# A change to a kernel

A Trainium2 kernel in raw Bass. Each change is traced through the code before it is run; then its result is given, and at the end why.

## The inputs

The reference program's inputs, by name, type and shape:

~~~text
x: float32 [4, 128, 128]
ctx_1024: float32 [4, 2048, 128]
mask_Bx1xSxS2_ik1: int32 [4, 1, 128, 2048]
L0_xattn_ln_g: float32 [128]
L0_xattn_ln_b: float32 [128]
L0_xattn_w_in: float32 [1024, 128]
L0_xattn_wp_w1: float32 [128, 256]
L0_xattn_wp_b1: float32 [128]
L0_xattn_wp_ln_g: float32 [128]
L0_xattn_wp_ln_b: float32 [128]
L0_xattn_wp_w2: float32 [3, 128]
L0_xattn_wp_b2: float32 [3]
L0_xattn_w_out: float32 [128, 1024]
L0_xattn_b_out: float32 [128]
L0_attn_Wq: float32 [128, 128]
L0_attn_bq: float32 [128]
L0_attn_Wk: float32 [128, 128]
L0_attn_bk: float32 [128]
L0_attn_Wv: float32 [128, 128]
L0_attn_bv: float32 [128]
L0_attn_Wo: float32 [128, 128]
L0_attn_bo: float32 [128]
L0_ffn_router_w: float32 [8, 128]
L0_ffn_w1: float32 [8, 512, 128]
L0_ffn_w2: float32 [8, 128, 512]
L1_xattn_W_fc: float32 [128, 128]
L1_xattn_b_fc: float32 [128]
L1_attn_Wq: float32 [128, 128]
L1_attn_Wv: float32 [128, 128]
L1_attn_q_norm_w: float32 [16, 8]
L1_attn_v_norm_w: float32 [16, 8]
L1_ffn_router_w: float32 [128, 8]
L1_ffn_router_b: float32 [8]
L1_ffn_w1: float32 [8, 128, 1024]
L1_ffn_w2: float32 [8, 512, 128]
~~~

## The kernel

This version passes the check below. Parts that the changes do not touch are left out, as marked.

~~~python
from contextlib import ExitStack
import concourse.bass as bass
from concourse import mybir
ALU = mybir.AluOpType
ACT = mybir.ActivationFunctionType
AX = mybir.AxisListType
F32 = mybir.dt.float32
F32R = mybir.dt.float32r
BF16 = mybir.dt.bfloat16
I32 = mybir.dt.int32
P = 128
EPS = 1e-5
RMS_EPS = 1e-8
# ... lines 14 to 27 stand in the diff
}
START_AT = {
    "pool": {"vaug": 1},
    "act": {"a_ev": 1, "e0_T0": 1, "e0_T1": 1, "e0_h": 1},
    "dve": {"t_ev": 1, "e0_add0": 1, "e0_add1": 1, "e1_add0": 1, "e1_add1": 1, "e1_h": 1, "ct_lo": 1, "smx": 1,
            "orow": 1},
    "pe": {"a_ps": 4, "e0_y0": 1, "e0_y1": 1, "e1_y0": 1, "e1_y1": 1, "ct_ps": 1,
           "st_unit0": 1, "st_unit1": 1, "st_unit2": 1, "st_unit3": 1},
}
class Chain:
    def __init__(self, eng, sem):
        self.eng, self.sem, self.base, self.n = eng, sem, 0, 0
    def __call__(self, ins):
        self.n += 1
        ins.then_inc(self.sem, 1)
        self.eng.wait_ge(self.sem, self.base + self.n)
    def loop(self, i, per):
        self.start = self.base + self.n
        self.base, self.n, self.per = i * per + self.start, 0, per
    def end_loop(self, count):
        assert self.n == self.per, self.n
        self.base, self.n = self.start + count * self.per, 0
def perceiver_two_layers(nc, T, out):
    x_d, ctx_d, mask_d = T["x"], T["ctx_1024"], T["mask_Bx1xSxS2_ik1"]
    B, S, D = x_d.shape
    S2 = ctx_d.shape[1]
    assert S == P and D == P
    H = T["L0_xattn_w_in"].shape[0] // D
    KT = S2 // P
    NQ = 4
    QUADS = KT // NQ
    NH = T["L1_attn_q_norm_w"].shape[0]
    HD = D // NH
    G = 4
    HG = NH // G
    VC = HD + 1
# ... lines 64 to 67 left out
    with ctx_stack as stack:
# ... lines 69 to 84 left out
        def at(name, value=1):
            if name in once:
                who, n = once[name]
                return sem(who + "_once"), n
            return sem(name), value + start_at.get(name, 0)
        def mark(name):
            if name not in once:
                return sem(name)
            who, n = once[name]
            given[who] += 1
            assert given[who] == n, (name, n, given[who])
            return sem(who + "_once")
        PS = stack.enter_context(nc.psum_tensor("banks", [P, 8, 512], F32))
# ... lines 98 to 121 left out
        xs = sb("xs", [P, B, D])
        xn = sb("xn", [P, B, D])
# ... lines 124 to 131 left out
        kp = sb("kp", [P, G, S2], F32R)
# ... lines 133 to 158 left out
        kp_f = kp[:, :, :].rearrange("p g n -> p (g n)")
# ... lines 160 to 231 left out
        ytmp = xn[:, :, :].rearrange("p b d -> p (b d)")
# ... lines 233 to 235 left out
        WF = 2 * FC * P
# ... lines 237 to 239 left out
        x5_lo = kp_f[:, 4 * WF + B * S:4 * WF + 2 * B * S]
# ... lines 241 to 253 left out
        junk = [view([512]), xn[:, :, :].rearrange("p b d -> p (b d)")]
# ... lines 255 to 257 left out
        qpack = view([G * B, P])
        qTall = view([G * B, S])
        nm = view([P])
# ... lines 261 to 324 left out
        def _(sp):
# ... lines 326 to 336 left out
            sp.dma_start(xs[:, :, :], x_d.rearrange("b s d -> s b d")).then_inc(mark("x_in"), 16)
# ... lines 338 to 380 left out
            def build_blocks(g):
                for j in range(HG):
                    for t, src in enumerate((ctxT_hi, ctxT_hi, ctxT_lo)):
                        r = 32 * j + 2 + HD * t
                        k0 = (HG * g + j) * HD
                        sp.dma_start(kp[r:r + HD, g, :].bitcast(F32), src[k0:k0 + HD, :].bitcast(F32)) \
                            .then_inc(mark("kp%d" % g), 16)
# ... lines 388 to 394 left out
            sp.wait_ge(*at("kp_ones"))
# ... lines 396 to 425 left out
            sp.wait_ge(*at("x6"))
            sp.dma_start(out.rearrange("b s d -> s b d"), xs[:, :, :]).then_inc(mark("out"), 16)
            sp.wait_ge(*at("out", 16))
        @block.gpsimd
        def _(pool):
# ... lines 431 to 445 left out
            ch(pool.affine_select(out=headmask[:, :], in_=headmask[:, :], compare_op=ALU.is_ge, fill=0.0,
                                  base=0, pattern=[[-HD, NH]], channel_multiplier=1))
            ch(pool.affine_select(out=headmask[:, :], in_=headmask[:, :], compare_op=ALU.is_ge, fill=0.0,
                                  base=HD - 1, pattern=[[HD, NH]], channel_multiplier=-1))
            for j in range(HG):
                ch(pool.memset(groupmask[32 * j:32 * j + 32, j:j + 1], 1.0))
            pool.iota(lastfirst[:, :], pattern=[[-1, E]], base=E, channel_multiplier=0,
                      allow_small_or_imprecise_dtypes=True)
            ch(pool.iota(gauss[:, :], pattern=[[1, S]], base=-(S // 2), channel_multiplier=0,
                         allow_small_or_imprecise_dtypes=True))
            pool.tensor_copy(identb[:, :], ident[:, :]).then_inc(mark("consts"), 1)
            pool.memset(vaug[:, :, :, 0:HG * VC].bitcast(F32), 1.0)
            ch(pool.memset(vaug[:, :, :, HG * VC:2 * HG * VC].bitcast(F32), 0.0))
            def rstd_of(name):
                pool.wait_ge(*at(name + "_var"))
                pool.tensor_tensor(rstd[:, :], vpe[:, :], neghalf[:, 0:B], ALU.pow) \
                    .then_inc(mark(name + "_rstd"), 1)
            pool.wait_ge(*at("gain_in", 32))
            with pool.Fori(0, B) as b:
                ch.loop(b, QUADS)
                for c in range(QUADS):
                    pool.wait_ge(*at("k_row", b * QUADS + (c + 1)))
                    xq = X[:, c * NQ:(c + 1) * NQ, :]
                    ch(pool.tensor_tensor(xq, xq, bc(rows[:, G_:G_ + 1, :], [P, NQ, D]), ALU.mult))
                    pool.tensor_tensor(xq, xq, bc(rows[:, B_:B_ + 1, :], [P, NQ, D]), ALU.add) \
                        .then_inc(mark("k_x"), 1)
                ch.end_loop(B)
            rstd_of("ln0")
            rstd_of("ln0b")
            pool.wait_ge(*at("q_mean"))
            for b in range(B):
                pool.wait_ge(*at("fq", b + 1))
                if b >= 2:
                    pool.wait_ge(*at("cov_b", b - 1))
                pool.tensor_tensor(qc[:, b % 2, :].rearrange("p (h d) -> p h d", h=H),
                                   fq[:, b, :].rearrange("p (h d) -> p h d", h=H),
                                   bc(q1[:, b * H:(b + 1) * H].unsqueeze(2), [P, H, D]), ALU.subtract) \
                    .then_inc(mark("qc"), 1)
# ... lines 484 to 494 stand in the diff
                hi, lo = (vaug[:, g, :, a * HG * VC:(a + 1) * HG * VC]
                          .rearrange("p t (j c) -> p t j c", j=HG)[:, :, :, 0:HD] for a in range(2))
                return src, hi, lo
            def values_hi(g):
                src, hi, lo = parts(g)
                ch(pool.tensor_tensor(hi, src, bc(ones[:, 0:1].unsqueeze(2).unsqueeze(3), [P, KT, HG, HD]),
                                      ALU.mult))
            def values_lo(g):
                src, hi, lo = parts(g)
                pool.tensor_tensor(lo, src, hi.bitcast(F32), ALU.subtract).then_inc(mark("vaug"), 1)
            def unit(b, g):
                cur = not (static(b) and b == B - 1 and g == G)
                if not cur:
                    return
                N0 = (b * G + g) * (KT // 2)
                for t in range(KT // 2):
                    half = slice(HG * S, 2 * HG * S)
                    pool.wait_ge(*at("phi", N0 + t + 1))
                    pool.tensor_tensor(p_lo[:, t % 2, half], pexp[:, t % 2, half],
                                       p_hi[:, t % 2, half].bitcast(F32), ALU.subtract) \
                        .then_inc(mark("plo_pool"), 1)
                    if not static(b) and t == 5:
                        if g == 1:
                            pool.wait_ge(*at("cx2", (b + 1) * (16 * QUADS) + 16 * QUADS))
                        pool.wait_ge(*at("orow", b * G + g))
                        values_hi(g - 1)
                    if not static(b) and t == 6:
                        values_lo(g - 1)
            pool.wait_ge(*at("cx2", 16 * QUADS))
            for g in range(G):
# ... lines 525 to 531 stand in the diff
            pool.wait_ge(*at("q1_T"))
            for b in range(1, B):
                if b >= 2:
                    pool.wait_ge(*at("s1_ps", b - 1))
                head_blocks(pool, b).then_inc(mark("qbd"), 1)
            rstd_of("ln5")
        @block.scalar
        def _(act):
            start(act, "act")
            def copy(dst, src, wait, value, done):
                act.wait_ge(*at(wait, value))
                act.activation(dst, src, ACT.Copy).then_inc(mark(done), 1)
            for k in range(2):
                copy(wT[:, 4 * k:4 * k + 4, :], PS[:, k, :].rearrange("p (a n) -> p a n", a=4),
                     "wT_ps", k + 1, "wT")
            def rows_sd(G1):
                act.wait_ge(*at("k_var", G1 + 1))
                act.activation(krstd[:, :], kvpe[:, :], ACT.Sqrt).then_inc(mark("k_sd"), 1)
            def xt(G1, c1):
                act.wait_ge(*at("xt_ps", G1 + 1))
                act.activation(XT_hi[:, c1 % 2, :], PS[:, 0, :], ACT.Copy).then_inc(mark("xt"), 1)
            def squares(b, c, j):
                t = c * NQ + j
                act.wait_ge(*at("f_ps", b * KT + (t + 1)))
                if not (isinstance(b, int) and t < 2):
                    act.wait_ge(*at("ssum", b * KT + (t - 1)))
                act.activation(sq[:, j % 2, :], PS[:, 1 + 2 * (j % 2):3 + 2 * (j % 2), :]
                               .rearrange("p a n -> p (a n)"), ACT.Square).then_inc(mark("sq"), 1)
            def step(b, c, prev, cur, nxt):
                G0 = b * QUADS + c
                if cur:
                    squares(b, c, 0)
                    squares(b, c, 1)
# ... lines 565 to 585 left out
            for k in range(2, 7):
                m = min(4, NW - 4 * k)
                copy(wT[:, 4 * k:4 * k + m, :], PS[:, k % 2, 0:m * P].rearrange("p (a n) -> p a n", a=m),
                     "wT_ps", k + 1, "wT")
            copy(xnT[:, :], PS[:, 2, :], "xq_T_ps", 1, "xq_T")
# ... lines 591 to 599 left out
            for h in range(H):
                copy(fqT[:, h, :], PS[:, h % 2, :], "fqT_ps", h + 1, "fqT")
            copy(comb[:, 0:4, :], PS[:, 4, :].rearrange("p (a n) -> p a n", a=4), "comb_ps", 1, "comb")
            copy(comb[:, 4:8, :], PS[:, 5, :].rearrange("p (a n) -> p a n", a=4), "comb_ps", 1, "comb")
# ... lines 604 to 608 left out
            for h in range(5):
                copy(fqT[:, h, :], PS[:, Z_BANKS[h % 3], :], "zt_ps", h + 1, "zt")
            act.wait_ge(*at("wp_logit"))
            act.activation(sm8[:, 8:11], sm8[:, 4:7], ACT.Exp).then_inc(mark("wp_exp"), 1)
            for h in range(5, H):
                copy(fqT[:, h, :], PS[:, Z_BANKS[h % 3], :], "zt_ps", h + 1, "zt")
            def mask_turned(b):
                for n in (2 * b, 2 * b + 1):
                    copy(maskT[:, 8 * n:8 * n + 8, :],
                         PS[:, 6 + n % 2, :].bitcast(BF16).rearrange("p (a n) -> p a n", a=8),
                         "maskT_ps", n + 1, "maskT")
            def key_hi(b, n):
                if n == 0 and not static(b):
                    for g in range(G):
                        act.wait_ge(*at("kp%d" % g, b * (16 * 3 * HG)))
                act.wait_ge(*at("ct_ps", b * QUADS + (n + 1)))
                act.activation(ctxT_hi[:, n * NQ * P:(n + 1) * NQ * P], PS[:, key_bank(b, n), :], ACT.Copy) \
                    .then_inc(mark("ct_hi"), 1)
            act.wait_ge(*at("gauss_sq"))
            act.activation(gauss[:, :], gauss[:, :], ACT.Exp, scale=-0.5).then_inc(mark("gauss"), 1)
            copy(xnT[:, :], PS[:, 0, :], "ln1_T_ps", 1, "ln1_T")
            mask_turned(0)
            mask_turned(1)
            act.wait_ge(*at("sc_max"))
            act.activation(sc[:, :, :], sc[:, :, :], ACT.Exp).then_inc(mark("sc_exp"), 1)
            mask_turned(2)
            copy(pT[:, :], PS[:, 0, :], "pT_ps", 1, "pT")
            copy(oT[:, :], PS[:, 1, :], "oT_ps", 1, "oT")
            mask_turned(3)
            key_hi(0, 0)
            key_hi(0, 1)
            copy(xnT[:, :], PS[:, 0, :], "ln2_T_ps", 1, "ln2_T")
            act.wait_ge(*at("r0_max"))
            act.activation(pr[:, :, :], lg[:, :, :], ACT.Exp).then_inc(mark("r0_exp"), 1)
            key_hi(0, 2)
            key_hi(0, 3)
            act.activation(warm[:, 0:1], ones[:, 0:1], ACT.Gelu)
            def step0(i, p):
                e, par = i * 2 + p, p % 2
                if not stage(i, p)[0]:
                    return
                act.wait_ge(*at("e0_y%d" % par, i + p // 2))
                act.wait_ge(*at("e0_T_ps", e * 2 + 1))
                act.activation(w1T[:, par, :], PS[:, 0, :], ACT.Copy).then_inc(mark("e0_T%d" % par), 1)
                act.wait_ge(*at("e0_T_ps", e * 2 + 2))
                act.activation(w2T[:, par, :], PS[:, 1, :], ACT.Copy).then_inc(mark("e0_T%d" % par), 1)
                for c in range(FC):
                    act.wait_ge(*at("e0_h_ps", e * FC + (c + 1)))
# ... lines 657 to 664 stand in the diff
            def unit(b, g):
                U = b * G + g
                cur = not (static(b) and b == B - 1 and g == G)
                prev = not (static(b) and g == 0)
                for t in range(KT // 2):
                    N = U * (KT // 2) + t
                    if cur:
                        act.wait_ge(*at("st_ps", N + 1))
                        if not (static(N) and N < 2):
                            act.wait_ge(*at("plo_dve", N - 1))
                            act.wait_ge(*at("plo_pool", N - 1))
                        act.activation(pexp[:, t % 2, :], PS[:, 2 * (t % 2):2 * (t % 2) + 2, :]
                                       .rearrange("p a n -> p (a n)"), ACT.Exp, scale=float(D) ** -0.5) \
                            .then_inc(mark("pexp"), 1)
                        act.wait_ge(*at("pexp", N + 1))
                        if not (static(N) and N < 2):
                            act.wait_ge(*at("pv", N - 1))
                        act.activation(p_hi[:, t % 2, :], pexp[:, t % 2, :], ACT.Copy).then_inc(mark("phi"), 1)
                    if not static(b) and (g, t) in KEYS:
                        key_hi(b + 1, KEYS[g, t])
                    if prev and t == 2:
                        act.wait_ge(*at("pv", U * (KT // 2)))
                        act.activation(o_t[0:2 * HG * VC, :], PS[0:2 * HG * VC, 6 + (g - 1) % 2, :], ACT.Copy) \
                            .then_inc(mark("o_t"), 1)
            phase_c(act, unit)
            copy(oT[:, :], PS[:, 0, :], "xo_T_ps", 1, "xo_T")
            copy(xT1[:, :], PS[:, 0, :], "ln4_T_ps", 1, "ln4_T")
            for bank, name, dst in ((1, "rms_q_ps", t1r), (2, "rms_v_ps", v1r)):
                act.wait_ge(*at(name))
                act.activation(dst[:, :, :].rearrange("p b d -> p (b d)"), PS[:, bank, :], ACT.Square) \
                    .then_inc(mark("rms_sq"), 1)
            act.wait_ge(*at("rms_ms"))
            act.activation(q_rms[:, :], q_ms[:, :], ACT.Sqrt).then_inc(mark("rms_sd"), 1)
            copy(qT1[:, :], PS[:, 3, :], "q1_T_ps", 1, "q1_T")
# ... lines 699 to 707 left out
            copy(xnT[:, :], PS[:, 0, :], "ln5_T_ps", 1, "ln5_T")
            act.wait_ge(*at("ln5_T"))
            act.activation(x5_hi, xnT[:, :], ACT.Copy).then_inc(mark("x5_hi"), 1)
            act.wait_ge(*at("r1_max"))
# ... lines 712 to 725 left out
        def _(dve):
# ... lines 727 to 736 left out
            def layer_norm(src, dst, name, beside=None):
                layer_norm_stats(src, name)
                if beside:
                    beside()
                dve.wait_ge(*at(name + "_rstd"))
                for b in range(B):
                    ins = dve.tensor_scalar(dst[:, b, :], src[:, b, :], mv[:, b, 0:1], rstd[:, b:b + 1],
                                            ALU.subtract, ALU.mult)
                ins.then_inc(mark(name), 1)
                dve.wait_ge(*at(name))
            def queries_normed():
                dve.wait_ge(*at("x_in", 16))
                layer_norm(xs, xn, "ln0")
                layer_norm_stats(xn, "ln0b")
            def queries_scaled():
                dve.wait_ge(*at("ln0b_rstd"))
                dve.wait_ge(*at("gain_in", 32))
                for b in range(B):
                    ins = dve.tensor_scalar(xn[:, b, :], xn[:, b, :], mv[:, b, 0:1], rstd[:, b:b + 1],
                                            ALU.subtract, ALU.mult)
                ch(ins)
                ch(dve.tensor_tensor(xn[:, :, :], xn[:, :, :], bc(rows[:, G_:G_ + 1, :], [P, B, D]), ALU.mult))
                dve.tensor_tensor(xn[:, :, :], xn[:, :, :], bc(rows[:, B_:B_ + 1, :], [P, B, D]), ALU.add) \
# ... lines 760 to 770 left out
            def norm_rows(b, c):
                dve.wait_ge(*at("k_sd", b * QUADS + (c + 1)))
                ch(dve.reciprocal(krstd[:, :], krstd[:, :]))
                for j in range(NQ):
                    t = c % QUADS * NQ + j
                    ins = dve.tensor_scalar(X[:, t, :], cx[:, t, :], kmv[:, j, 0:1], krstd[:, j:j + 1],
                                            ALU.subtract, ALU.mult)
                ins.then_inc(mark("k_row"), 1)
            def turned_lo(b, c):
                dve.wait_ge(*at("xt", b * QUADS + c + 1))
                dve.tensor_tensor(XT_lo[:, c % 2, :], PS[:, 0, :], XT_hi[:, c % 2, :].bitcast(F32), ALU.subtract) \
# ... lines 782 to 868 left out
            dve.tensor_tensor(wbar_lo, wbar[:, :], wbar_hi.bitcast(F32), ALU.subtract)
            dve.wait_ge(*at("w_hi"))
            dve.tensor_tensor(w_lo, wT[:, W_IN:W_IN + H, :].rearrange("p h d -> p (h d)"), w_hi.bitcast(F32),
                              ALU.subtract).then_inc(mark("wbar_lo"), 1)
# ... lines 873 to 889 left out
            ch(dve.tensor_tensor(q2[:, :], qss[:, :], q2[:, :], ALU.subtract))
# ... lines 891 to 927 left out
            dve.wait_ge(*at("wp_rstd"))
            ch(dve.tensor_scalar(h8[:, 1, :], h8[:, 0, :], h8m[:, 0:1], h8r[:, 0:1], ALU.subtract, ALU.mult))
# ... lines 930 to 937 left out
            dve.tensor_scalar(sm8[:, 4:7], sm8[:, 4:7], sm8[:, 7:8], None, ALU.subtract) \
# ... lines 939 to 962 left out
            ch(dve.tensor_tensor(xs[:, :, :], xs[:, :, :], bc(rows[:, BOUT:BOUT + 1, :], [P, B, D]), ALU.add))
            dve.wait_ge(*at("out0_ps", H))
            for b in range(B):
                ins = dve.tensor_tensor(xs[:, b, :], xs[:, b, :], PS[:, [0, 1, 4, 5][b], 0:D], ALU.add)
# ... lines 967 to 972 left out
            def key_lo(b, n):
                dve.wait_ge(*at("ct_hi", b * QUADS + (n + 1)))
                dve.tensor_tensor(ctxT_lo[:, n * NQ * P:(n + 1) * NQ * P], PS[:, key_bank(b, n), :],
                                  ctxT_hi[:, n * NQ * P:(n + 1) * NQ * P].bitcast(F32), ALU.subtract) \
                    .then_inc(mark("ct_lo"), 1)
            layer_norm(xs, xn, "ln1", lambda: mask_numbers(0))
# ... lines 979 to 992 left out
            dve.tensor_tensor(sc[:, :, :], sc[:, :, :], bc(s4[:, :].unsqueeze(2), [P, B, S]), ALU.subtract) \
# ... lines 994 to 999 left out
            def add_rows(bank, bias, done):
                ch(dve.tensor_tensor(xs[:, :, :], xs[:, :, :], bc(rows[:, bias:bias + 1, :], [P, B, D]), ALU.add))
                dve.wait_ge(*at(done))
                ch(dve.tensor_tensor(xs[:, :, :], xs[:, :, :], PS[:, bank, :].rearrange("p (b d) -> p b d", b=B),
# ... lines 1004 to 1012 left out
            def router_softmax(name, bias):
# ... lines 1014 to 1019 left out
                ch(dve.tensor_reduce(out=s4[:, :], in_=lg[:, :, :], axis=AX.X, op=ALU.max))
                dve.tensor_tensor(lg[:, :, :], lg[:, :, :], bc(s4[:, :].unsqueeze(2), [P, B, E]), ALU.subtract) \
                    .then_inc(mark(name + "_max"), 1)
                dve.wait_ge(*at(name + "_exp"))
                ch(dve.tensor_reduce(out=s4[:, :], in_=pr[:, :, :], axis=AX.X, op=ALU.add))
                ch(dve.reciprocal(r4[:, :], s4[:, :]))
                ch(dve.tensor_tensor(pr[:, :, :], pr[:, :, :], bc(r4[:, :].unsqueeze(2), [P, B, E]), ALU.mult))
            layer_norm(xs, xn, "ln2")
            key_lo(0, 0)
            key_lo(0, 1)
            router_softmax("r0", None)
            best(pr[:, :, :], oh[:, :, :])
            ch(dve.scalar_tensor_tensor(lg[:, :, :], oh[:, :, :], -4.0, pr[:, :, :], ALU.mult, ALU.add))
            best(lg[:, :, :], oh2[:, :, :])
            ch(dve.tensor_tensor(oh[:, :, :], oh[:, :, :], oh2[:, :, :], ALU.add))
            ch(dve.tensor_tensor(wgt[:, :, :], oh[:, :, :].rearrange("p b e -> p e b"),
                                 pr[:, :, :].rearrange("p b e -> p e b"), ALU.mult))
            key_lo(0, 2)
            key_lo(0, 3)
            def combine(e, par, n, layer):
                dve.wait_ge(*at("e%d_y%d" % (layer, par), n))
                ch(dve.tensor_tensor(ytmp[:, :].rearrange("p (b d) -> p b d", b=B),
                                     PS[:, 6 + par, :].rearrange("p (b d) -> p b d", b=B),
                                     bc(wgt[:, bass.ds(e, 1), :].rearrange("p a b -> p (a b)").unsqueeze(2),
                                        [P, B, D]), ALU.mult))
                dve.tensor_tensor(acc[:, :], acc[:, :], ytmp[:, :], ALU.add) \
                    .then_inc(mark("e%d_add%d" % (layer, par)), 1)
                dve.wait_ge(*at("e%d_add%d" % (layer, par), n))
            ch(dve.memset(acc[:, :], 0.0))
            def step0(i, p):
                if stage(i, p)[1]:
                    combine(i * 2 + (p - 1), (p + 1) % 2, i + (p + 1) // 2, 0)
            experts(dve, step0, ch)
# ... lines 1053 to 1071 stand in the diff
                                  bc(qTall[:, bass.ds(n_dyn, 1), :], [P, HG, S]), bm, ALU.mult) \
                    .then_inc(mark("qp1"), 1)
            def chunk_max(mask, C0, c):
                dve.wait_ge(*at("smx_ps", C0 + (c + 1)))
                if not (static(C0) and C0 + c < 2):
                    dve.wait_ge(*at("smx", C0 + c - 1))
                k0 = c % HC * 512
                dve.memset(gate[:, 1 + c % 2:2 + c % 2], 0.0)
                dve.tensor_tensor_reduce(out=junk[c % 2], in0=PS[:, 4 + c % 2, :], in1=mask[:, k0:k0 + 512],
                                         scale=1.0, scalar=LOWEST, op0=ALU.add, op1=ALU.max,
                                         accum_out=mx[:, c:c + 1]).then_inc(mark("smx"), 1)
            def q_max(U1):
                dve.wait_ge(*at("smx", U1 * HC * HG))
                nv = nm[:, :].rearrange("p (j r) -> p j r", j=HG)
                ch(dve.tensor_reduce(out=nmax[:, :], in_=mx[:, :].rearrange("p (j a) -> p j a", a=HC),
                                     axis=AX.X, op=ALU.max, negate=True))
                ch(dve.tensor_copy(nv[:, :, 0].bitcast(F32R), nmax[:, :]))
                dve.tensor_tensor(nv[:, :, 1], nmax[:, :], nv[:, :, 0], ALU.subtract).then_inc(mark("nm"), 1)
            def q_shift(n_dyn, U1, par):
                dve.wait_ge(*at("nmT_ps", U1))
                ch(dve.tensor_tensor(qs2[:, :], PS[:, 4, 0:P],
                                     qTall[:, bass.ds(n_dyn, 1), :].rearrange("p a n -> p (a n)"), ALU.add))
                dve.tensor_tensor(qp2[:, par, :].rearrange("p (j q) -> p j q", j=HG),
                                  bc(qs2[:, :].unsqueeze(1), [P, HG, S]), bm, ALU.mult).then_inc(mark("qp2"), 1)
            def finish_unit(b, g):
                dve.wait_ge(*at("o_t_ps", b * G + g + 1))
                R = 2 * HG * VC + VC
                hi, lo = (PS[:, 6 + g % 2, a * HG * VC:a * HG * VC + (HG - 1) * R + VC + (R - VC)]
                          .rearrange("p (j r) -> p j r", r=R)[:, :, 0:VC] for a in range(2))
                ch(dve.tensor_copy(osum[:, :, :], hi))
                ch(dve.tensor_tensor(osum[:, :, :], lo, osum[:, :, :], ALU.add))
                ch(dve.reciprocal(rec4[:, :], osum[:, :, HD]))
                dve.tensor_tensor(orow[:, bass.ds(b, 1), g * HG * HD:(g + 1) * HG * HD]
# ... lines 1105 to 1115 stand in the diff
            def rest(b, g, t):
                dve.wait_ge(*at("phi", (b * G + g) * (KT // 2) + t + 1))
                dve.tensor_tensor(p_lo[:, t % 2, 0:HG * S], pexp[:, t % 2, 0:HG * S],
                                  p_hi[:, t % 2, 0:HG * S].bitcast(F32), ALU.subtract).then_inc(mark("plo_dve"), 1)
            def unit(b, g):
                U = b * G + g
                cur = not (static(b) and b == B - 1 and g == G)
                prev = not (static(b) and g == 0)
                follow = cur and not (static(b) and b == B - 1 and g == G - 1)
                c = 0
                for t in range(KT // 2):
                    if prev and t == 0:
                        rest(b, g - 1, KT // 2 - 1)
                    if follow:
                        for k in range(CHUNKS[t]):
                            chunk_max(mnow if (g + 1) % G else mnext, (U + 1) * HC * HG, c)
                            c += 1
                            if cur and k == 0 and t > 0:
                                rest(b, g, t - 1)
                    if cur and t > 0 and not (follow and CHUNKS[t]):
                        rest(b, g, t - 1)
                    if not static(b) and (g, t) in KEYS:
                        key_lo(b + 1, KEYS[g, t])
                    if t == 5 and not (static(b) and b == B - 1 and g + 2 >= G):
                        q_blocks(U + 2, g % 2)
                    if follow and t == 6:
                        q_max(U + 2)
                    if follow and t == 7:
                        q_shift(U + 1, U + 2, (g + 1) % 2)
                    if prev and t == 4:
                        finish_unit(b, g - 1)
                    if not static(b) and t == 3 and g in (1, 3):
# ... lines 1148 to 1151 left out
            layer_norm(xs, xn, "ln4")
            for n, src in enumerate((t1r, v1r)):
                dve.wait_ge(*at("rms_sq", n + 1))
                ins = dve.tensor_reduce(out=q_ms[:, n * B * NH:(n + 1) * B * NH],
                                        in_=src[:, :, :].rearrange("p b (h d) -> p (b h) d", d=HD),
                                        axis=AX.X, op=ALU.add)
            ch(ins)
            dve.tensor_scalar(q_ms[:, :], q_ms[:, :], 1.0 / HD, RMS_EPS, ALU.mult, ALU.add) \
                .then_inc(mark("rms_ms"), 1)
            dve.wait_ge(*at("rms_sd"))
            ch(dve.reciprocal(q_rms[:, :], q_rms[:, :]))
            for n, (name, dst, wrow) in enumerate((("rms_q", q1r, QW), ("rms_v", v1r, VW))):
                ch(dve.tensor_tensor(dst[:, :, :].rearrange("p b (h d) -> p (b h) d", d=HD),
                                     PS[:, 1 + n, :].rearrange("p (h d) -> p h d", d=HD),
                                     bc(q_rms[:, n * B * NH:(n + 1) * B * NH].unsqueeze(2), [P, B * NH, HD]),
# ... lines 1167 to 1172 left out
            head_blocks(dve, 0).then_inc(mark("qbd0"), 1)
# ... lines 1174 to 1197 left out
            ch(dve.tensor_tensor(xs[:, :, :], xs[:, :, :], PS[:, 0, :].rearrange("p (b d) -> p b d", b=B), ALU.add))
            def wide_rest(i, p):
# ... lines 1200 to 1203 left out
                dve.tensor_tensor(wide_lo[:, p % 2, :], wide1[:, p % 2, :], wide_hi[:, p % 2, :].bitcast(F32),
                                  ALU.subtract).then_inc(mark("e1_lo"), 1)
            layer_norm(xs, xn, "ln5", lambda: wide_rest(0, 0))
            dve.wait_ge(*at("x5_hi"))
            dve.tensor_tensor(x5_lo, xnT[:, :], x5_hi.bitcast(F32), ALU.subtract).then_inc(mark("x5_lo"), 1)
# ... lines 1209 to 1226 left out
            dve.tensor_tensor(xs[:, :, :], xs[:, :, :], acc[:, :].rearrange("p (b d) -> p b d", b=B), ALU.add) \
                .then_inc(mark("x6"), 1)
        @block.tensor
        def _(pe):
# ... lines 1231 to 1233 left out
            def turn(dst, src, n=P):
                return pe.transpose(dst, src, ident[0:n, 0:n])
            def turn_rows(src, bank, wait, done):
                pe.wait_ge(*at(wait))
                for b in range(B):
                    ins = turn(PS[:, bank, b * P:(b + 1) * P], src[:, b, :])
                ins.then_inc(mark(done), 1)
            pe.wait_ge(*at("consts"))
            pe.wait_ge(*at("w_in", 16))
            for k in range(2):
                for n in range(4):
                    ins = turn(PS[:, k, n * P:(n + 1) * P], w[:, 4 * k + n, :])
# ... lines 1246 to 1249 left out
            def turn_x(G1, c1):
# ... lines 1251 to 1253 left out
                for j in range(NQ):
                    ins = turn(PS[:, 0, j * P:(j + 1) * P], X[:, c1 % QUADS * NQ + j, :])
# ... lines 1256 to 1309 left out
            for k in range(2, 7):
                if k >= 4:
                    pe.wait_ge(*at("wT", k - 1))
                for n in range(4):
                    if 4 * k + n < NW:
                        ins = turn(PS[:, k % 2, n * P:(n + 1) * P], w[:, 4 * k + n, :])
# ... lines 1316 to 1318 left out
            turn_rows(xn, 2, "xq", "xq_T_ps")
            turn(PS[:, 3, 0:E], small[0:E, 0, :], E)
            turn(PS[:, 3, E:E + 3], small[0:3, 1, :], 3).then_inc(mark("small_ps"), 1)
# ... lines 1322 to 1343 left out
            for h in range(H):
                if h >= 2:
                    pe.wait_ge(*at("fqT", h - 1))
                for b in range(B):
                    ins = turn(PS[:, h % 2, b * S:(b + 1) * S], fq[:, b, h * D:(h + 1) * D])
# ... lines 1349 to 1374 left out
            turn(PS[:, 3, 256:256 + H], h8[:, 2, :], 8).then_inc(mark("h1T_ps"), 1)
# ... lines 1376 to 1412 left out
            def turn_keys(b, n):
# ... lines 1414 to 1418 left out
                for a in range(NQ):
                    ins = turn(PS[:, key_bank(b, n), a * P:(a + 1) * P], cx2[:, n * NQ + a, :])
                ins.then_inc(mark("ct_ps"), 1)
            turn_rows(xn, 0, "ln1", "ln1_T_ps")
# ... lines 1423 to 1460 left out
                    ins.then_inc(mark(done), 1)
            turn_rows(xn, 0, "ln2", "ln2_T_ps")
            pe.wait_ge(*at("ln2_T"))
            route("r0", rwT[:, :])
            turn_keys(0, 2)
            turn_keys(0, 3)
            pe.wait_ge(*at("r0_max"))
            def step0(i, p):
                e, par, n = i * 2 + p, p % 2, i + p // 2
                cur, prev = stage(i, p)
                if cur:
                    pe.wait_ge(*at("w1_0_%d" % par, n * 16 + 16))
                    if prev:
                        pe.wait_ge(*at("e0_T%d" % (1 - par), (i + (p + 1) // 2) * 2))
                    for c in range(FC):
                        ins = turn(PS[:, 0, c * P:(c + 1) * P], raw1[:, par, c * P:(c + 1) * P])
                    ins.then_inc(mark("e0_T_ps"), 1)
                    pe.wait_ge(*at("w2_0_%d" % par, n * 16 + 16))
                    for c in range(FC):
                        ins = turn(PS[:, 1, c * P:(c + 1) * P], raw2[:, par, c * P:(c + 1) * P])
                    ins.then_inc(mark("e0_T_ps"), 1)
                if prev:
                    pe.wait_ge(*at("e0_h", e * FC))
                    pe.wait_ge(*at("e0_add%d" % (1 - par), i + (p - 1) // 2))
                for c in range(FC):
                    if prev:
                        expert_rows(1 - par, c, "e0_y%d" % (1 - par))
                    if cur:
                        if c == 0:
                            pe.wait_ge(*at("e0_T%d" % par, n * 2 + 2))
                        mm(PS[:, 2 + c, :], w1T[:, par, c * P:(c + 1) * P], xnT[:, :]).then_inc(mark("e0_h_ps"), 1)
                if not prev:
# ... lines 1493 to 1504 stand in the diff
                j, k0 = c // HC, c % HC * 512
                mm(PS[:, 4 + c % 2, :], qp1[:, par, j * S:(j + 1) * S], kp[:, g, k0:k0 + 512]) \
                    .then_inc(mark("smx_ps"), 1)
            def scores(b, g, t, beside):
                U = b * G + g
                N = U * (KT // 2) + t
                if t == 0:
                    pe.wait_ge(*at("qp2", U + 1))
                if not (static(N) and N < 2):
                    pe.wait_ge(*at("pexp", N - 1))
                for a in range(2):
                    kt = 2 * t + a
                    bank = 2 * (t % 2) + a
                    ins = mm(PS[:, bank, :], kp[:, g % G, kt * P:(kt + 1) * P], qp2[:, g % 2, :], True, False)
                    if kt == KT - 1:
                        ins.then_inc(mark("st_unit%d" % (g % G)), 1)
                    ins = mm(PS[:, bank, :].rearrange("p (j q) -> p j q", j=HG), identb[:, :],
                             maskT[:, bass.ds((b + g // G) * KT + kt, 1), :].to_broadcast([P, HG, S]), False, True)
                    if a == 0:
                        beside()
                ins.then_inc(mark("st_ps"), 1)
            def weigh(b, g, t, beside):
                U = b * G + g
                N = U * (KT // 2) + t
                if t == 0:
                    pe.wait_ge(*at("vaug", U + 1))
                    if not static(b) and g == 2:
                        pe.wait_ge(*at("ct_lo", (b + 1) * QUADS + QUADS))
                    if not (static(U) and U < 2):
                        pe.wait_ge(*at("orow", U - 1))
                dst = PS[0:2 * HG * VC, 6 + g % 2, :]
                pe.wait_ge(*at("phi", N + 1))
# ... lines 1537 to 1545 left out
            def unit(b, g):
# ... lines 1547 to 1552 left out
                def chunk(t):
# ... lines 1554 to 1556 left out
                    if c == 0:
                        pe.wait_ge(*at("kp%d" % g1, (b + (g + 1) // G) * (16 * 3 * HG) + 16 * 3 * HG))
                        pe.wait_ge(*at("qp1", U + 2))
                        pe.wait_ge(*at("qp2", U + 1))
                    scores_for_max((U + 1) * HC * HG, (g + 1) % 2, g1, c)
                    done[0] += 1
                for t in range(KT // 2):
                    def beside():
                        chunk(t)
                    if prev and t == 0:
                        weigh(b, g - 1, KT // 2 - 2, lambda: None)
                    if cur:
                        scores(b, g, t, beside)
                        beside()
                    if t >= 2:
                        if cur:
                            weigh(b, g, t - 2, beside)
                    elif prev and t == 1:
                        weigh(b, g - 1, KT // 2 - 1, beside)
                    beside()
                    if follow and t == 7:
                        pe.wait_ge(*at("nm", U + 2))
                        turn(PS[:, 4, 0:P], nm[:, :]).then_inc(mark("nmT_ps"), 1)
                    if prev and t == 3:
                        pe.wait_ge(*at("o_t", U))
                        for j in range(HG):
                            ins = turn(PS[:, 6 + (g - 1) % 2, j * 2 * HG * VC:(j + 1) * 2 * HG * VC],
                                       o_t[0:2 * HG * VC, j * S:(j + 1) * S], 2 * HG * VC)
                        ins.then_inc(mark("o_t_ps"), 1)
                    if not static(b) and (g, t) in KEYS:
                        if KEYS[g, t] == 0:
                            pe.wait_ge(*at("orow", U))
                        turn_keys(b + 1, KEYS[g, t])
                assert not follow or done[0] == HC * HG
# ... lines 1591 to 1597 stand in the diff
            pe.wait_ge(*at("orow", B * G))
            for b in range(B):
                ins = turn(PS[:, 0, b * S:(b + 1) * S], orow[:, b, :])
            ins.then_inc(mark("xo_T_ps"), 1)
            pe.wait_ge(*at("xo_T"))
            for b in range(B):
                ins = mm(PS[:, 1, b * D:(b + 1) * D], oT[:, b * S:(b + 1) * S], wT[:, WFC, :])
            ins.then_inc(mark("fc_ps"), 1)
            turn_rows(xn, 0, "ln4", "ln4_T_ps")
            pe.wait_ge(*at("ln4_T"))
            for bank, n, name in ((1, WQ1, "rms_q_ps"), (2, WV1, "rms_v_ps")):
                for b in range(B):
                    ins = mm(PS[:, bank, b * D:(b + 1) * D], xT1[:, b * S:(b + 1) * S], wT[:, n, :])
                ins.then_inc(mark(name), 1)
            turn_rows(q1r, 3, "rms_q", "q1_T_ps")
            pe.wait_ge(*at("q1_T"))
            pe.wait_ge(*at("rms_v"))
            def causal_scores(b):
                pe.wait_ge(*(at("qbd", b) if b >= 1 else at("qbd0")))
                if b >= 1:
                    pe.wait_ge(*at("s1", b))
                for k in range(4):
                    ins = mm(PS[:, 4 + k, :], xT1[:, b * S:(b + 1) * S],
                             qbd[:, b % 2, k * HG * S:(k + 1) * HG * S])
                ins.then_inc(mark("s1_ps"), 1)
            def causal_rows(b):
                pe.wait_ge(*at("s1", b + 1))
                if b >= 2:
                    pe.wait_ge(*at("o1_own", b - 1))
                for g in range(G):
                    r = g * HG * HD
                    ins = pe.matmul(PS[r:r + HG * HD, 1 + b % 2, :], v1r[:, b, r:r + HG * HD],
# ... lines 1630 to 1632 left out
            def causal_turn(b):
                pe.wait_ge(*at("o1_own", b + 1))
                turn(PS[:, 0, b * D:(b + 1) * D], o1s[:, :]).then_inc(mark("o1_T"), 1)
# ... lines 1636 to 1643 left out
            turn_rows(xn, 0, "ln5", "ln5_T_ps")
            pe.wait_ge(*at("ln5_T"))
            route("r1", rw1[:, :])
            pe.wait_ge(*at("r1_max"))
            def step1(i, p):
# ... lines 1649 to 1652 left out
                for c in range(FC):
                    if cur:
                        if not (static(e) and e * FC + c < 2):
                            pe.wait_ge(*at("e1_h", e * FC + (c - 1)))
                        for a in range(2):
# ... lines 1658 to 1661 left out
                            mm(dst, hi, x5_lo, False, False)
# ... lines 1663 to 1671 left out
            pe.wait_ge(*at("x5_lo"))
# ... lines 1673 to 1696 left out
~~~

## The check

Each version is built for the chip and then run in the instruction-level simulator with its race detector on. The run must end, and the outputs must be finite and agree with the reference within bounds. A version can fail by a data race, a semaphore race, a deadlock, NaN or inf, wrong values, a read of memory that it has not written, or a refusal by the build. The simulator fills memory that was never written with NaN and refuses most reads of bytes that still belong to an earlier tile.

## Change 1, to the kernel above

~~~diff
--- before.py
+++ after.py
@@ -14,14 +14,14 @@
 MASKED = -1e20
 LOWEST = -3.0e38
 ONCE = {
-    "pool": ["consts", "ln0_rstd", "ln0b_rstd", "wp_rstd", "kp_ones", "ln1_rstd", "ln2_rstd", "ln3_rstd",
+    "pool": ["consts", "ln0_rstd", "ln0b_rstd", "wp_rstd", "ln1_rstd", "kp_ones", "ln2_rstd", "qpack_0", "ln3_rstd",
              "ln4_rstd", "ln5_rstd"],
     "act": ["w_hi", "xq_T", "q_norm", "cov_norm", "decorr", "wp_exp", "gauss", "ln1_T", "sc_exp", "pT", "oT", "ln2_T",
             "r0_exp", "xo_T", "ln4_T", "rms_sd", "q1_T", "ln5_T", "x5_hi", "r1_exp"],
     "dve": ["wbar", "wbar_lo", "ln0_var", "ln0", "ln0b_var", "xq", "q_mean", "q_ss", "qratio", "small_cp", "covsum", "meanx",
             "cov_ss", "feats", "wp_var", "h1", "h1T", "wp_logit", "coef8", "coef", "gauss_sq", "x1",
             "ln1_var", "ln1", "qk", "v0", "sc_max", "probs", "ln2_var", "ln2", "r0_max", "x3",
-            "ln3_var", "ln3", "qpack", "ln4_var", "ln4", "rms_ms", "rms_q", "rms_v", "qbd0", "ln5_var", "ln5", "x5_lo", "r1_max", "x6"],
+            "ln3_var", "ln3", "ln4_var", "ln4", "rms_ms", "rms_q", "rms_v", "qbd0", "ln5_var", "ln5", "x5_lo", "r1_max", "x6"],
     "pe": ["xq_T_ps", "small_ps", "qsum_ps", "comb_ps", "cov_tot", "feats_ps", "h1_ps", "h1T_ps", "wp_ps", "coef_ps",
            "ln1_T_ps", "qk_ps", "v_ps", "sc_ps", "pT_ps", "oT_ps", "o0_ps", "ln2_T_ps", "r0_ps", "xo_T_ps",
            "fc_ps", "ln4_T_ps", "rms_q_ps", "rms_v_ps", "q1_T_ps", "ln5_T_ps", "r1_ps"],
@@ -484,11 +484,15 @@
             pool.wait_ge(*at("wp_var"))
             pool.tensor_tensor(h8r[:, 0:1], h8m[:, 1:2], neghalf[0:8, 0:1], ALU.pow).then_inc(mark("wp_rstd"), 1)
             ch(pool.memset(kp[:, :, :].bitcast(F32), 0.0))
-            for j in range(HG - 1):
-                ch(pool.memset(kp[32 * j:32 * j + 2, :, :].bitcast(F32), 1.0))
-            pool.memset(kp[96:98, :, :].bitcast(F32), 1.0).then_inc(mark("kp_ones"), 1)
+            for j in range(HG):
+                if j == 2:
+                    rstd_of("ln1")
+                    pool.wait_ge(*at("ln1_rstd"))
+                ones_rows = pool.memset(kp[32 * j:32 * j + 2, :, :].bitcast(F32), 1.0)
+                if j < HG - 1:
+                    ch(ones_rows)
+            ones_rows.then_inc(mark("kp_ones"), 1)
             pool.wait_ge(*at("kp_ones"))
-            rstd_of("ln1")
             rstd_of("ln2")
             def parts(g):
                 src = cx2[:, :, g * HG * HD:(g + 1) * HG * HD].rearrange("p t (j d) -> p t j d", j=HG)
@@ -525,7 +529,9 @@
                 values_hi(g)
                 values_lo(g)
             pool.wait_ge(*at("x3"))
-            pool.memset(qpack[:, :, :], 0.0).then_inc(mark("qpack_0"), 1)
+            qpv = qpack[:, :, :].rearrange("p n (j r) -> p (n j) r", j=HG)
+            pool.memset(qpv[:, :, 0:2], 0.0)
+            pool.memset(qpv[:, :, 2 + 3 * HD:], 0.0).then_inc(mark("qpack_0"), 1)
             rstd_of("ln3")
             phase_c(pool, unit, ch, G)
             rstd_of("ln4")
@@ -657,8 +663,7 @@
                     act.activation(hT[:, par, c * B * S:(c + 1) * B * S], PS[:, 2 + c, :], ACT.Gelu) \
                         .then_inc(mark("e0_h"), 1)
             experts(act, step0)
-            copy(qTall[:, 0:4, :], PS[:, 0, :].rearrange("p (a n) -> p a n", a=4), "qTall_ps", 1, "qTall")
-            for k in range(1, 4):
+            for k in range(B):
                 copy(qTall[:, 4 * k:4 * k + 4, :], PS[:, k, :].rearrange("p (a n) -> p a n", a=4),
                      "qTall_ps", k + 1, "qTall")
             act.activation(warm[:, 1:2], ones[:, 0:1], ACT.Exp)
@@ -1053,19 +1058,17 @@
             dve.tensor_tensor(xs[:, :, :], xs[:, :, :], acc[:, :].rearrange("p (b d) -> p b d", b=B), ALU.add) \
                 .then_inc(mark("x3"), 1)
             dve.wait_ge(*at("x3"))
-            layer_norm(xs, xn, "ln3")
+            layer_norm(xs, xn, "ln3", lambda: dve.memset(nm[:, :], 0.0))
             qr_hi = q_one[:, :].bitcast(F32R)
             ch(dve.tensor_copy(qr_hi, xn[:, :, :].rearrange("p b d -> p (b d)")))
-            dve.wait_ge(*at("qpack_0"))
-            ch(dve.memset(nm[:, :], 0.0))
             qv = qpack[:, :, :].rearrange("p (b g) (j r) -> p b (g j) r", g=G, j=HG)
             hi_v = q_one[:, :].rearrange("p (b h d) -> p b h d", b=B, d=HD)
             xn_v = xn[:, :, :].rearrange("p b (h d) -> p b h d", d=HD)
             for b in range(B):
                 dve.tensor_copy(qv[:, b, :, 2:2 + HD], hi_v[:, b])
                 dve.tensor_copy(qv[:, b, :, 2 + 2 * HD:2 + 3 * HD], hi_v[:, b])
-                ins = dve.tensor_tensor(qv[:, b, :, 2 + HD:2 + 2 * HD], xn_v[:, b], hi_v[:, b], ALU.subtract)
-            ins.then_inc(mark("qpack"), 1)
+                dve.tensor_tensor(qv[:, b, :, 2 + HD:2 + 2 * HD], xn_v[:, b], hi_v[:, b], ALU.subtract) \
+                    .then_inc(mark("qpack"), 1)
             bm = bc(groupmask[:, :].unsqueeze(2), [P, HG, S])
             def q_blocks(n_dyn, par):
                 dve.tensor_tensor(qp1[:, par, :].rearrange("p (j q) -> p j q", j=HG),
@@ -1105,11 +1108,12 @@
                                   .rearrange("p a (j d) -> p (a j) d", d=HD), osum[:, :, 0:HD],
                                   bc(rec4[:, :].unsqueeze(2), [P, HG, HD]), ALU.mult).then_inc(mark("orow"), 1)
                 dve.wait_ge(*at("orow", b * G + g + 1))
-            dve.wait_ge(*at("qTall", 4))
+            dve.wait_ge(*at("qTall"))
             q_blocks(0, 0)
-            q_blocks(1, 1)
             for c in range(HC * HG):
                 chunk_max(maskb[:, 0, :], 0, c)
+            dve.wait_ge(*at("qTall", B))
+            q_blocks(1, 1)
             q_max(1)
             q_shift(0, 1, 0)
             ch(dve.tensor_copy(mnow[:, :], maskb[:, 0, :]))
@@ -1493,12 +1497,14 @@
                     pe.wait_ge(*at("ct_lo", QUADS))
             experts(pe, step0)
             pe.wait_ge(*at("x3"))
-            pe.wait_ge(*at("qpack"))
-            for k in range(4):
-                for a in range(4):
-                    ins = turn(PS[:, k, a * P:(a + 1) * P], qpack[:, 4 * k + a, :])
+            def turn_queries(b):
+                pe.wait_ge(*at("qpack", b + 1))
+                for a in range(G):
+                    ins = turn(PS[:, b, a * P:(a + 1) * P], qpack[:, b * G + a, :])
                 ins.then_inc(mark("qTall_ps"), 1)
-            pe.wait_ge(*at("qTall", 4))
+            pe.wait_ge(*at("qpack_0"))
+            turn_queries(0)
+            turn_queries(1)
             def scores_for_max(C0, par, g, c):
                 if not (static(C0) and C0 + c < 2):
                     pe.wait_ge(*at("smx", C0 + c - 1))
@@ -1591,7 +1597,10 @@
             pe.wait_ge(*at("kp0", 16 * 3 * HG))
             pe.wait_ge(*at("qp1"))
             for c in range(HC * HG):
+                if c in (2, 4):
+                    turn_queries(1 + c // 2)
                 scores_for_max(0, 0, 0, c)
+            pe.wait_ge(*at("qTall", B))
             pe.wait_ge(*at("nm"))
             turn(PS[:, 4, 0:P], nm[:, :]).then_inc(mark("nmT_ps"), 1)
             phase_c(pe, unit)
~~~

### Trace

1. Hunks, in order.
 - ONCE: the `pool` list becomes `wp_rstd, ln1_rstd, kp_ones, ln2_rstd, qpack_0, ln3_rstd`; `qpack` leaves the `dve` list.
 - Pool: the `kp` ones loop gets `rstd_of("ln1")` and a self-wait at j == 2.
 - Pool: `qpack` is cleared by two partial memsets instead of one full memset.
 - ACT: the four `qTall` copies become one loop over `range(B)`.
 - DVE: the `nm` memset moves into the `ln3` layer norm; the `qpack_0` wait goes; `qpack` is marked once per b.
 - DVE: `q_blocks(0, 0)` waits for `qTall` 1, and `q_blocks(1, 1)` moves behind the chunk loop with a wait for B.
 - PE: `turn_queries(b)` on bank b; 0 and 1 come before the chunk loop, 2 and 3 inside it, then `qTall` B.

2. Do the once-lists match program order, given `assert given[who] == n`? Pool marks `wp_rstd` (4), `ln1_rstd` (5, inside the loop), `kp_ones` (6), `ln2_rstd` (7), `qpack_0` (8), `ln3_rstd` (9). This is the list's order. On DVE, `mark("qpack")` now takes its own semaphore, and `qpack_0` gives its own up. `at("qpack", b + 1)` has no START_AT entry, so its values are 1 to 4. The asserts hold.

3. Can Pool's new stop for `ln1_var` make a cycle? Pool now reaches `kp_ones` only after `ln1_var`. SP waits for `kp_ones`, and the `kp` block copies read `ctxT_hi` and `ctxT_lo`. ACT issues `key_hi(0, 0)` after `ln1_T`, and DVE issues `key_lo(0, 0)` after `layer_norm(xs, xn, "ln2")`, so those copies already come after ln1. `mask_numbers(0)` runs as `beside`, after `layer_norm_stats` gave `ln1_var`, so even a mask load behind `kp_ones` does not hold `ln1_var` back. SP lines 396 to 425 are left out; a load there that `x1` needs would be a cycle, but no printed line shows one.

4. The `kp` writes: rows 0:2 and 32:34 are chained. Then comes `ln1_rstd` with its self-wait, rows 64:66 are chained, and rows 96:98 give `kp_ones`. The chain count is still three in the loop. The last memset is issued after the chained ones have finished, so SP's wait covers all eight rows. `rstd` is written under the same `ln1_var` wait as before.

5. Do the two partial memsets and DVE's three writes cover `qpack`, without overlap? `t == 7` must be the last trip of `range(KT // 2)`, since `nm` is turned there, and `maskT` takes sixteen blocks per b, so KT = 16. The `kp` rows run `32 * j + 2 + HD * t` for t of 0 to 2. With r = P / HG = 32, `2 + 3 * HD` must fit 32; `G = 4`, and HG = 4 by four 32-row groups, give NH = 16 and HD = 8. Pool writes 0:2 and 26:32 of each group. DVE writes 2:10, 18:26 and 10:18. All 32 columns are written once and the ranges are disjoint, so dropping DVE's `qpack_0` wait leaves no overlapping write. The (n j) merge has steps 128 and 32, with 4 × 32 = 128, so it is a legal view. `memset` on GpSimd to SBUF is legal.

6. Does PE see both parts? `pe.wait_ge(*at("qpack_0"))` stands before `turn_queries(0)`. The first memset has no increment. The Trainium skill's GPSIMD page says each core starts N+1 after finishing its share of N, and that an instruction completes when all eight cores are done; so the second's completion implies the first's. Neither memset reads anything, so the page's stale-read warning does not apply.

7. Could PE's wait for `pool_once` 8 be met by `ln3_rstd`? No self-wait stands between the two Pool instructions. By the same page the memset completes no later than the following `tensor_tensor`, so 8 comes from the memset and 9 from the power. Both increments come from one queue.

8. `qpack` and `nm` are views of an arena. Did the removed wait protect earlier users of those bytes? Pool's own memset waited only for `x3`, which DVE itself gives and waits for before ln3. `x3` follows every `combine`, each of which waited for `e0_y`, so PE's layer-0 reads of `hT` and `w2T` are finished. The wait also implied Pool's `values_hi` and `values_lo`, which read `cx2` and write `vaug`; both live through the attention phase. Lines 241 to 253, just before the views, are left out.

9. Is `nm` zero before its first use? The memset precedes `ln3`, whose semaphore DVE waits on. `q_max(1)` writes columns 0 and 1 of each group much later, and PE turns `nm` only after `at("nm")`. Dropping `ch` around the memset leaves no reader uncovered.

10. DVE's per-b mark: for b = 0 two copies and a subtract, whose increment gives 1. VectorE is strict FIFO, and the skill's ordering concern is a following read on the same engine without a wait; here the reader is PE behind the semaphore. `qr_hi` was chained before. PE reads `qpack[:, 0:4]` while DVE writes 4:8, which are different bytes. The last trip gives 4.

11. Pipeline by hand.
 - PE turns b = 0 and 1 into banks 0 and 1, giving `qTall_ps` 1 and 2.
 - ACT copies bank 0 to `qTall[:, 0:4]`, giving `qTall` 1. DVE passes `at("qTall")` and `q_blocks(0, 0)` reads entry 0, which is in that copy. `qp1` becomes 1.
 - PE passes `qp1` and writes c = 0 and 1 to banks 4 and 5. At c = 2 it turns b = 2 into bank 2 after `qpack` 3, already given. Then it waits for `smx` 1.
 - At c = 4 it turns b = 3 into bank 3. `qpack` 4 is already given by then too, so PE does not wait for DVE at this turn. The last trip, c = 15, waits for `smx` 14.
 - DVE finishes chunk 15, waits for `qTall` 4, which needs only ACT and `qTall_ps` 4, then does `q_blocks(1, 1)`, `q_max(1)` and `q_shift`.
 - PE waits for `qTall` 4, then `nm`.
 No cycle appears. With 16 chunks both trips 2 and 4 happen.

12. Bank conflicts? PE writes bank 2 or 3 while ACT reads bank 0, 1 or 2: each bank is written once and copied after its own `qTall_ps`. DVE reads only 4 and 5 meanwhile. Banks 0 to 3 had their last layer-0 readers in ACT before `x3`. Unit scores write 0 to 3 only after PE's `qTall` B, which replaces the early wait. `nmT` goes to bank 4 after `nm`, hence after all `smx`.

13. `junk[1]` is `xn`. Chunk 1 overwrites it on DVE after DVE's own `qpack` reads; `turn_queries(2)` reads `qpack`, not `xn`. `q_blocks(1, 1)` moved later: unit 0 on PE waits for `qp1` 2 at its first chunk, so it is covered. Half 1 of `qp1` has no earlier reader in this phase.

14. No printed line yields a fault. The riskiest new access is DVE writing `qpack` beside Pool's clearing; the disjoint columns 2:26 against 0:2 and 26:32 close it, and PE's `qpack_0` wait joins both. What remains uncertain is the unseen SP order around `kp_ones` and the arena layout. The forecast is a pass.

Verdict before the run: it passes the check (chance of passing: 82 in 100).

### Result

The version passed the check.

## Why change 1 passed

A near version failed with a data race:

~~~text
RaceCondition: Serialization hazard (Pool instruction with Q7 core 0 writing SBUF partitions 32-47 then Pool instruction with Q7 core 2 writing SBUF partitions 32-47): the earlier instruction is Pool instruction #68 and engine Pool is only synchronized with Pool instructions through #66 when the current instruction issues; two Q7 cores both reading, or both writing, the same 16 SBUF partitions at the same time can corrupt data and hang the Pool engine (seen on trn2 hardware). Make the Pool engine wait for the earlier instruction's completion before it issues the current one.
Earlier instruction:
[cut]
~~~

From that version to this one:

~~~diff
--- before.py
+++ after.py
@@ -488,6 +488,10 @@
                 if j == 2:
                     rstd_of("ln1")
-                ins = pool.memset(kp[32 * j:32 * j + 2, :, :].bitcast(F32), 1.0)
-            ins.then_inc(mark("kp_ones"), 1)
+                    pool.wait_ge(*at("ln1_rstd"))
+                ones_rows = pool.memset(kp[32 * j:32 * j + 2, :, :].bitcast(F32), 1.0)
+                if j < HG - 1:
+                    ch(ones_rows)
+            ones_rows.then_inc(mark("kp_ones"), 1)
+            pool.wait_ge(*at("kp_ones"))
             rstd_of("ln2")
             def parts(g):
~~~

The change moves `rstd_of("ln1")` between memsets that start at partitions 32 and 64. `rstd[:, :]` covers all 128 partitions, so its Q7 cores count from 0 and core 2 writes 32-47. The memset of `kp[32 * j:32 * j + 2, :, :]` for j = 1 counts cores from 32, so its core 0 writes in that same block. The deciding rule comes from the message: two Q7 cores both writing the same 16 partitions need a completion wait between the instructions.

The near version did not chain the row memsets. Its message says that Pool was synchronized through #66 while #68 was outstanding. Likely #66 is the chained clearing of `kp`, #68 the memset for j = 1 and the later instruction the `ln1` power; the message does not name the second.

Here `if j < HG - 1: ch(ones_rows)` makes Pool wait for j = 1 before the power. `pool.wait_ge(*at("ln1_rstd"))` orders the power, whose cores 4 and 6 write 64-79 and 96-111, before the memsets for j = 2 and 3. `pool.wait_ge(*at("kp_ones"))` protects `rstd_of("ln2")` from the last one. The kernel before the change had `rstd_of("ln1")` behind chained memsets and that same wait. Dropping only one of the added waits is not run.

On a chip. No chip run of this version is shown, and a pass in the simulator leaves that open.

The trace in hindsight. The forecast was right. Step 4 comes nearest: it records the chained memsets and "`ln1_rstd` with its self-wait", but checks only coverage of the eight rows, the chain count of three and the `ln1_var` wait before `rstd`. It never asks which Q7 core writes which partitions, so the real risk of the move stays unclosed, and step 14 ranks the `qpack` columns as riskiest instead. Steps 3 and 8 rested on left-out lines: the SP order around `kp_ones` and the arena placement. The pass settles both doubts for the simulated run.

To carry over. When a full-partition Pool instruction is moved among Pool instructions that start at other partitions, count each one's Q7 cores from its own start. Where two different cores write the same 16 partitions, find the completion wait between the instructions.
